# Pacing the table-fill DMAs of `FillRows` in `issue_part` and `issue`

A Trainium2 kernel in raw Bass, reviewed for correctness before it was run.

## The reference

~~~python
import numpy as np
import jax
import jax.numpy as jnp
def _softmax(x, axis=-1):
    return jax.nn.softmax(x, axis=axis)
def _gelu(x):
    return jax.nn.gelu(x, approximate=True)
def _silu(x):
    return jax.nn.silu(x)
def _sigmoid(x):
    return jax.nn.sigmoid(x)
def _layernorm(x, axis=-1, eps=1e-05):
    m = jnp.mean(x, axis=axis, keepdims=True)
    v = jnp.var(x, axis=axis, keepdims=True)
    return (x - m) / jnp.sqrt(v + eps)
def _scatter_add(tgt, idx, src, axis=0):
    return tgt.at[idx].add(src)
def _segment_sum(src, seg, n):
    return jax.ops.segment_sum(src, seg, n)
kernel_name = 'mk_gnn_resnorm_d4_gnn_r64_1f97db'
def setup_inputs(seed: int=0):
    np.random.seed(seed)
    _w = jnp.asarray
    def _rec_inputs():
        import jax
        import jax.numpy as jnp
        _gk = jax.random.key(seed)
        x = -0.0001006 + 1 * jax.random.normal(jax.random.fold_in(_gk, 1), (100000, 96), jnp.float32)
        src = jax.random.randint(jax.random.fold_in(_gk, 2), (50000,), 0, 100000, jnp.int32)
        dst = jnp.minimum((100000 * jax.random.uniform(jax.random.fold_in(_gk, 3), (50000,)) ** 2.0).astype(jnp.int32), 99999)
        _o = jnp.argsort(dst, stable=True)
        src = src[_o]
        dst = dst[_o]
        edge_weight1 = 0.000614103 + 0.999867 * jax.random.normal(jax.random.fold_in(_gk, 12), (50000, 1), jnp.float32)
        return (x, src, dst, edge_weight1)
    x, src, dst, edge_weight1 = _rec_inputs()
    def _L0_gnn_setup():
        import jax, jax.numpy as jnp
        import numpy as np
        K = 10
        ALPHA = 0.1
        BETA = 0.9
        N_NODES = 50000
        N_EDGES = 12500
        D_FEAT = 96
        key = jax.random.key(seed)
        k1, k2, k3 = jax.random.split(key, 3)
        x = jax.random.normal(k1, (N_NODES, D_FEAT), dtype=jnp.float32)
        row = jax.random.randint(k2, (N_EDGES,), 0, N_NODES, dtype=jnp.int64)
        col = jax.random.randint(k3, (N_EDGES,), 0, N_NODES, dtype=jnp.int64)
        edge_index = jnp.stack([row, col], axis=0)
        return {'x': x, 'edge_index': edge_index}
    _L0_gnn_all = _L0_gnn_setup()
    _L0_gnn_in = {k: v for k, v in _L0_gnn_all.items() if k in ()}
    del _L0_gnn_all
    def _L1_gnn_setup():
        import jax, jax.numpy as jnp
        import numpy as np
        N = 50000
        E = 12500
        C_IN = 96
        C_OUT = 96
        key = jax.random.key(seed)
        k1, k2, k3 = jax.random.split(key, 3)
        x = jax.random.normal(k1, (N, C_IN), dtype=jnp.float32)
        edge_index = jax.random.randint(k2, (2, E), 0, N, dtype=jnp.int64)
        W = jax.random.normal(k3, (C_IN, C_OUT), dtype=jnp.float32) / np.sqrt(C_IN)
        b = jnp.zeros((C_OUT,), dtype=jnp.float32)
        prelu_a = jnp.full((1,), 0.25, dtype=jnp.float32)
        return {'x': x, 'W': W, 'b': b, 'prelu_a': prelu_a, 'edge_index': edge_index}
    _L1_gnn_all = _L1_gnn_setup()
    _L1_gnn_in = {k: v for k, v in _L1_gnn_all.items() if k in ('W', 'b', 'prelu_a')}
    del _L1_gnn_all
    def _L2_gnn_setup():
        import jax, jax.numpy as jnp
        import numpy as np
        N, C, E = (50000, 96, 12500)
        SCALES = (2, 3, 4)
        BN_EPS = 1e-05
        def _cheb(x, prop, w, b):
            K = w.shape[0]
            Tx0 = x
            out = Tx0 @ w[0]
            if K > 1:
                Tx1 = prop(Tx0)
                out = out + Tx1 @ w[1]
                for k in range(2, K):
                    Tx2 = 2.0 * prop(Tx1) - Tx0
                    out = out + Tx2 @ w[k]
                    Tx0, Tx1 = (Tx1, Tx2)
            return out + b
        key = jax.random.key(seed)
        ks = jax.random.split(key, 16)
        inp = {'x': jax.random.normal(ks[0], (N, C), dtype=jnp.float32), 'edge_index': jax.random.randint(ks[1], (2, E), 0, N, dtype=jnp.int64)}
        s = 1.0 / np.sqrt(C)
        for i, k in enumerate(SCALES):
            inp[f'w{k}'] = jax.random.uniform(ks[2 + 2 * i], (k, C, C), jnp.float32, -s, s)
            inp[f'b{k}'] = jax.random.uniform(ks[3 + 2 * i], (C,), jnp.float32, -s, s)
        s3 = 1.0 / np.sqrt(3 * C)
        inp['attn_w'] = jax.random.uniform(ks[8], (3 * C, 3), jnp.float32, -s3, s3)
        inp['attn_b'] = jax.random.uniform(ks[9], (3,), jnp.float32, -s3, s3)
        inp['fus_w'] = jax.random.uniform(ks[10], (3 * C, C), jnp.float32, -s3, s3)
        inp['fus_b'] = jax.random.uniform(ks[11], (C,), jnp.float32, -s3, s3)
        inp['bn_gamma'] = jnp.ones((C,), jnp.float32)
        inp['bn_beta'] = jnp.zeros((C,), jnp.float32)
        return inp
    _L2_gnn_all = _L2_gnn_setup()
    _L2_gnn_in = {k: v for k, v in _L2_gnn_all.items() if k in ('w2', 'b2', 'w3', 'b3', 'w4', 'b4', 'attn_w', 'attn_b', 'fus_w', 'fus_b', 'bn_gamma', 'bn_beta')}
    del _L2_gnn_all
    def _L3_gnn_setup():
        import jax, jax.numpy as jnp
        import numpy as np
        N = 50000
        E = 12500
        C = 96
        def _lin_params(key, fan_in, fan_out):
            k1, k2 = jax.random.split(key)
            bound = 1.0 / np.sqrt(fan_in)
            W = jax.random.uniform(k1, (fan_in, fan_out), minval=-bound, maxval=bound, dtype=jnp.float32)
            b = jax.random.uniform(k2, (fan_out,), minval=-bound, maxval=bound, dtype=jnp.float32)
            return (W, b)
        def _gine_conv(x, src, dst, e, W1, b1, W2, b2):
            msg = jax.nn.relu(x[src] + e)
            agg = jax.ops.segment_sum(msg, dst, num_segments=x.shape[0])
            h = x + agg
            h = jax.nn.relu(h @ W1 + b1)
            h = jax.nn.relu(h @ W2 + b2)
            return h
        key = jax.random.key(seed)
        ks = jax.random.split(key, 10)
        x = jax.random.normal(ks[0], (N, C), dtype=jnp.float32)
        edge_index = jax.random.randint(ks[1], (2, E), 0, N, dtype=jnp.int64)
        edge_attr = jax.random.normal(ks[2], (E, 1), dtype=jnp.float32)
        W_l0, b_l0 = _lin_params(ks[3], 1, C)
        W_l1, b_l1 = _lin_params(ks[4], C, C)
        W00, b00 = _lin_params(ks[5], C, C)
        W01, b01 = _lin_params(ks[6], C, C)
        W10, b10 = _lin_params(ks[7], C, C)
        W11, b11 = _lin_params(ks[8], C, C)
        return {'x': x, 'edge_index': edge_index, 'edge_attr': edge_attr, 'W_l0': W_l0, 'b_l0': b_l0, 'W_l1': W_l1, 'b_l1': b_l1, 'W00': W00, 'b00': b00, 'W01': W01, 'b01': b01, 'W10': W10, 'b10': b10, 'W11': W11, 'b11': b11}
    _L3_gnn_all = _L3_gnn_setup()
    _L3_gnn_in = {k: v for k, v in _L3_gnn_all.items() if k in ('W_l0', 'b_l0', 'W_l1', 'b_l1', 'W00', 'b00', 'W01', 'b01', 'W10', 'b10', 'W11', 'b11')}
    del _L3_gnn_all
    return {'x': x, 'src': src, 'dst': dst, 'edge_weight1': edge_weight1, 'L1_gnn_W': _L1_gnn_in['W'], 'L1_gnn_b': _L1_gnn_in['b'], 'L1_gnn_prelu_a': _L1_gnn_in['prelu_a'], 'L2_gnn_w2': _L2_gnn_in['w2'], 'L2_gnn_b2': _L2_gnn_in['b2'], 'L2_gnn_w3': _L2_gnn_in['w3'], 'L2_gnn_b3': _L2_gnn_in['b3'], 'L2_gnn_w4': _L2_gnn_in['w4'], 'L2_gnn_b4': _L2_gnn_in['b4'], 'L2_gnn_attn_w': _L2_gnn_in['attn_w'], 'L2_gnn_attn_b': _L2_gnn_in['attn_b'], 'L2_gnn_fus_w': _L2_gnn_in['fus_w'], 'L2_gnn_fus_b': _L2_gnn_in['fus_b'], 'L2_gnn_bn_gamma': _L2_gnn_in['bn_gamma'], 'L2_gnn_bn_beta': _L2_gnn_in['bn_beta'], 'L3_gnn_W_l0': _L3_gnn_in['W_l0'], 'L3_gnn_b_l0': _L3_gnn_in['b_l0'], 'L3_gnn_W_l1': _L3_gnn_in['W_l1'], 'L3_gnn_b_l1': _L3_gnn_in['b_l1'], 'L3_gnn_W00': _L3_gnn_in['W00'], 'L3_gnn_b00': _L3_gnn_in['b00'], 'L3_gnn_W01': _L3_gnn_in['W01'], 'L3_gnn_b01': _L3_gnn_in['b01'], 'L3_gnn_W10': _L3_gnn_in['W10'], 'L3_gnn_b10': _L3_gnn_in['b10'], 'L3_gnn_W11': _L3_gnn_in['W11'], 'L3_gnn_b11': _L3_gnn_in['b11']}
def reference(x, src, dst, edge_weight1, L1_gnn_W, L1_gnn_b, L1_gnn_prelu_a, L2_gnn_w2, L2_gnn_b2, L2_gnn_w3, L2_gnn_b3, L2_gnn_w4, L2_gnn_b4, L2_gnn_attn_w, L2_gnn_attn_b, L2_gnn_fus_w, L2_gnn_fus_b, L2_gnn_bn_gamma, L2_gnn_bn_beta, L3_gnn_W_l0, L3_gnn_b_l0, L3_gnn_W_l1, L3_gnn_b_l1, L3_gnn_W00, L3_gnn_b00, L3_gnn_W01, L3_gnn_b01, L3_gnn_W10, L3_gnn_b10, L3_gnn_W11, L3_gnn_b11):
    import jax
    import jax.numpy as jnp
    def _L0_gnn_ref(x, edge_index):
        import jax, jax.numpy as jnp
        import numpy as np
        K = 10
        ALPHA = 0.1
        BETA = 0.9
        N_NODES = 50000
        N_EDGES = 12500
        D_FEAT = 96
        n = x.shape[0]
        row, col = (edge_index[0], edge_index[1])
        ones = jnp.ones((edge_index.shape[1],), dtype=x.dtype)
        deg_row = jnp.maximum(jax.ops.segment_sum(ones, row, num_segments=n), 1.0)
        deg_col = jnp.maximum(jax.ops.segment_sum(ones, col, num_segments=n), 1.0)
        w = jax.lax.rsqrt(deg_row[row] * deg_col[col])
        def spmm(feat):
            msg = feat[col] * w[:, None]
            return jax.ops.segment_sum(msg, row, num_segments=n)
        h = x
        out = h
        for _ in range(K):
            out = spmm(out) * BETA + h * ALPHA
        theta = BETA ** K + ALPHA * sum((BETA ** i for i in range(K)))
        return out / jnp.asarray(theta, dtype=x.dtype)
    def _L1_gnn_ref(x, W, b, prelu_a, edge_index):
        import jax, jax.numpy as jnp
        import numpy as np
        N = 50000
        E = 12500
        C_IN = 96
        C_OUT = 96
        n = x.shape[0]
        row, col = (edge_index[0], edge_index[1])
        loop = jnp.arange(n, dtype=edge_index.dtype)
        row = jnp.concatenate([row, loop])
        col = jnp.concatenate([col, loop])
        deg = jax.ops.segment_sum(jnp.ones_like(col, dtype=x.dtype), col, num_segments=n)
        dinv = jnp.where(deg > 0, jax.lax.rsqrt(deg), jnp.zeros_like(deg))
        norm = dinv[row] * dinv[col]
        h = x @ W
        msg = h[row] * norm[:, None]
        out = jax.ops.segment_sum(msg, col, num_segments=n) + b
        return jnp.where(out >= 0, out, prelu_a * out)
    def _L2_gnn_ref(x, edge_index, w2, b2, w3, b3, w4, b4, attn_w, attn_b, fus_w, fus_b, bn_gamma, bn_beta):
        import jax, jax.numpy as jnp
        import numpy as np
        N, C, E = (50000, 96, 12500)
        SCALES = (2, 3, 4)
        BN_EPS = 1e-05
        def _cheb(x, prop, w, b):
            K = w.shape[0]
            Tx0 = x
            out = Tx0 @ w[0]
            if K > 1:
                Tx1 = prop(Tx0)
                out = out + Tx1 @ w[1]
                for k in range(2, K):
                    Tx2 = 2.0 * prop(Tx1) - Tx0
                    out = out + Tx2 @ w[k]
                    Tx0, Tx1 = (Tx1, Tx2)
            return out + b
        n = x.shape[0]
        row, col = (edge_index[0], edge_index[1])
        deg = jax.ops.segment_sum(jnp.ones(row.shape[0], x.dtype), row, num_segments=n)
        dis = jnp.where(deg > 0, jax.lax.rsqrt(jnp.maximum(deg, 1.0)), 0.0)
        wn = -(dis[row] * dis[col])
        def prop(h):
            return jax.ops.segment_sum(wn[:, None] * h[row], col, num_segments=n)
        feats = [_cheb(x, prop, w2, b2), _cheb(x, prop, w3, b3), _cheb(x, prop, w4, b4)]
        concat = jnp.concatenate(feats, axis=1)
        scale_w = jax.nn.softmax(concat @ attn_w + attn_b, axis=1)
        fused = jnp.concatenate([feats[i] * scale_w[:, i:i + 1] for i in range(3)], axis=1)
        h = fused @ fus_w + fus_b
        mean = jnp.mean(h, axis=0)
        var = jnp.mean((h - mean) ** 2, axis=0)
        h = (h - mean) * jax.lax.rsqrt(var + BN_EPS) * bn_gamma + bn_beta
        return jax.nn.relu(h)
    def _L3_gnn_ref(x, edge_index, edge_attr, W_l0, b_l0, W_l1, b_l1, W00, b00, W01, b01, W10, b10, W11, b11):
        import jax, jax.numpy as jnp
        import numpy as np
        N = 50000
        E = 12500
        C = 96
        def _lin_params(key, fan_in, fan_out):
            k1, k2 = jax.random.split(key)
            bound = 1.0 / np.sqrt(fan_in)
            W = jax.random.uniform(k1, (fan_in, fan_out), minval=-bound, maxval=bound, dtype=jnp.float32)
            b = jax.random.uniform(k2, (fan_out,), minval=-bound, maxval=bound, dtype=jnp.float32)
            return (W, b)
        def _gine_conv(x, src, dst, e, W1, b1, W2, b2):
            msg = jax.nn.relu(x[src] + e)
            agg = jax.ops.segment_sum(msg, dst, num_segments=x.shape[0])
            h = x + agg
            h = jax.nn.relu(h @ W1 + b1)
            h = jax.nn.relu(h @ W2 + b2)
            return h
        src, dst = (edge_index[0], edge_index[1])
        e = jax.nn.relu(edge_attr @ W_l0 + b_l0) @ W_l1 + b_l1
        h = _gine_conv(x, src, dst, e, W00, b00, W01, b01)
        h = jax.nn.relu(h)
        h = _gine_conv(h, src, dst, e, W10, b10, W11, b11)
        h = jax.nn.relu(h)
        return h
    edge_index = jnp.stack([src, dst])
    x = _layernorm(x + _L0_gnn_ref(x, edge_index), axis=-1)
    x = _layernorm(x + _L1_gnn_ref(x, L1_gnn_W, L1_gnn_b, L1_gnn_prelu_a, edge_index), axis=-1)
    x = _layernorm(x + _L2_gnn_ref(x, edge_index, L2_gnn_w2, L2_gnn_b2, L2_gnn_w3, L2_gnn_b3, L2_gnn_w4, L2_gnn_b4, L2_gnn_attn_w, L2_gnn_attn_b, L2_gnn_fus_w, L2_gnn_fus_b, L2_gnn_bn_gamma, L2_gnn_bn_beta), axis=-1)
    x = _layernorm(x + _L3_gnn_ref(x, edge_index, edge_weight1, L3_gnn_W_l0, L3_gnn_b_l0, L3_gnn_W_l1, L3_gnn_b_l1, L3_gnn_W00, L3_gnn_b00, L3_gnn_W01, L3_gnn_b01, L3_gnn_W10, L3_gnn_b10, L3_gnn_W11, L3_gnn_b11), axis=-1)
    return x
_drawn_inputs = setup_inputs
def setup_inputs(seed=0):
    import zlib
    import numpy as np
    out = dict(_drawn_inputs(seed))
    spreads = {'L1_gnn_b': (0.0, 0.1), 'L2_gnn_bn_gamma': (1.0, 0.2), 'L2_gnn_bn_beta': (0.0, 0.1)}
    factors = {'edge_weight1': 3.53,
     'L2_gnn_b2': 5.921,
     'L2_gnn_b3': 6.239,
     'L2_gnn_b4': 3.812,
     'L2_gnn_attn_b': 5.706,
     'L2_gnn_fus_b': 8.0,
     'L3_gnn_W_l0': 3.534,
     'L3_gnn_b_l0': 3.115,
     'L3_gnn_b_l1': 7.647,
     'L3_gnn_b00': 8.0,
     'L3_gnn_b01': 7.748,
     'L3_gnn_b10': 3.487}
    for name, (base, spread) in spreads.items():
        noise = np.random.default_rng([zlib.crc32(name.encode()), seed]).standard_normal(out[name].shape)
        drawn = base * np.exp(spread * noise) if base else spread * noise
        out[name] = jnp.asarray(drawn.astype(out[name].dtype))
    for name, factor in factors.items():
        out[name] = (out[name] * factor).astype(out[name].dtype)
    return out
~~~

## The kernel before

This version passed the check below.

Parts that the change does not touch are left out, as marked.

~~~python
from contextlib import ExitStack
import concourse.bass as bass
from concourse import mybir
P = 128
C = 96
WIDE = C + 4
MIX = 3 * C + 4
GROUP = 14
QUADS = ((0, 4), (4, 4), (8, 4), (12, 2))
EDGE, RAW, WORK, AHEAD = 7, 8, 4, 5
PARTS = ((0, 4), (4, 3))
STEPS = EDGE + 1
NOWHERE = 1 << 20
K_HOPS, ALPHA, BETA = 10, 0.1, 0.9
THETA = BETA ** K_HOPS + ALPHA * sum(BETA ** i for i in range(K_HOPS))
LN_EPS = 1e-5
BN_EPS = 1e-5
ALU = mybir.AluOpType
ACT = mybir.ActivationFunctionType
F32 = mybir.dt.float32
BF16 = mybir.dt.bfloat16
I32 = mybir.dt.int32
AX_X = mybir.AxisListType.X
# ... lines 24 to 46 left out
class Phase:
    def __init__(self, nc, name, sems):
        self.nc, self.name, self.names = nc, name, sems
    def __enter__(self):
        self.stack = ExitStack()
        self.sems = {s: self.nc.alloc_semaphore(f"{self.name}_{s}") for s in self.names}
        return self
    def sbuf(self, name, shape, dtype=F32):
        return self.stack.enter_context(self.nc.sbuf_tensor(f"{self.name}_{name}", shape, dtype))
    def psum(self, name, shape, dtype=F32):
        return self.stack.enter_context(self.nc.psum_tensor(f"{self.name}_{name}", shape, dtype))
# ... lines 58 to 90 left out
def sort_edges(nc, k, name, fields, table, fills=None, maps=None):
    L, E, W = k.L, k.E, len(fields)
    inner, outer = L.bit_length() - 1, (P * L).bit_length() - 1
    full, rem = E // L, E % L
    sems = ["filled", "loaded", "own", "shown", "turned", "copied", "sorted", "stored"]
    with Phase(nc, name, sems + (fills.SEMS if fills else []) + (maps.SEMS if maps else [])) as ph:
        s = ph.sems
# ... lines 98 to 115 left out
        def _(sp):
# ... lines 117 to 128 left out
            for w in range(W):
                sp.dma_start(table[w, :].rearrange("(p t) -> p t", p=P), along[:, w, :])\
                  .then_inc(s["stored"], 16)
            sp.wait_ge(s["stored"], 16 * W)
        if fills or maps:
            @block.gpsimd
# ... lines 135 to 227 left out
class MapScatter:
    SEMS = ["map_made", "map_scattered"]
# ... lines 230 to 246 left out
class Side:
    def __init__(self, name, stack, nc, T):
        def sb(what, shape, dtype=F32):
            return stack.enter_context(nc.sbuf_tensor(f"{name}_{what}", shape, dtype))
# ... lines 251 to 262 left out
def load_side(nc, k, side, table, map_slot, weight=None):
    T = k.T
# ... lines 265 to 524 left out
class Finish:
    SEMS = []
# ... lines 527 to 549 left out
class Residual:
    SEMS = [f"residual{w}" for w in range(WORK)]
    LEAD = WORK - 1
# ... lines 553 to 581 left out
class Store(Finish):
    SEMS = [f"stored{w}" for w in range(WORK)] + Residual.SEMS
# ... lines 584 to 593 left out
    def sync(self, ph, sp, b):
# ... lines 595 to 597 left out
        sp.dma_start(self.out[:, b * EDGE:(b + 1) * EDGE, :], ph.edge["sums"][:, b % WORK, :, :])\
          .then_inc(ph.sems[f"stored{b % WORK}"], 16)
    def slot_free(self, ph, eng, b):
        if b >= WORK:
            eng.wait_ge(ph.sems[f"stored{b % WORK}"], b // WORK * 16)
    def vector(self, ph, dve, b):
        if self.residual:
# ... lines 605 to 609 left out
    def pool_end(self, ph, pool):
        s = ph.sems
        for w in range(WORK):
            pool.wait_ge(s[f"stored{w}"], 16 * (ph.edge["batches"] // WORK))
        pool.wait_ge(s["fixed"], 1)
        pool.indirect_dma_start(
# ... lines 616 to 618 left out
class Scatter(Finish):
    SEMS = [f"scattered{w}" for w in range(WORK)]
# ... lines 621 to 652 left out
    def slot_free(self, ph, eng, b):
        self.scatter_free(ph, eng, b)
class ScatterHop(Scatter):
    SEMS = Scatter.SEMS + Residual.SEMS
    def __init__(self, nc, k, out, residual):
        super().__init__(nc, k, out)
        self.residual = Residual(nc, k, residual)
    def buffers(self, ph, k):
        self.residual.buffers(ph)
    def sync_start(self, ph, sp):
        self.residual.sync_start(ph, sp)
    def sync(self, ph, sp, b):
        self.residual.sync(ph, sp, b)
    def vector(self, ph, dve, b):
        self.slot_free(ph, dve, b)
        self.residual.vector(ph, dve, b)
    def scalar(self, ph, act, b):
        pass
class MixHops(Scatter):
    SEMS = Scatter.SEMS + [f"hops{w}" for w in range(WORK)] + ["hop_turned", "hop_copied", "mixed", "mixed_out"]
    def __init__(self, nc, k, out, hop1, hop2, folded):
        super().__init__(nc, k, out)
        self.hops = [hop[0:k.EP, :].rearrange("(p t) c -> p t c", p=P) for hop in (hop1, hop2)]
        self.folded = folded
    def buffers(self, ph, k):
        self.loaded = ph.sbuf("hops", [P, WORK, 2, EDGE, C])
        self.turned = ph.sbuf("hops_turned", [C, 2, 3, P])
        self.mixed = ph.sbuf("mixed", [P, WORK, EDGE, MIX])
        self.fix_mixed = ph.sbuf("fix_mixed", [P, MIX])
        self.turning = ph.psum("turning", [C, 3, P])
        self.mixing = [ph.psum(f"mixing{n}", [P, 512]) for n in range(2)]
    def sync(self, ph, sp, b):
        s = ph.sems
        if b >= WORK:
            sp.wait_ge(s["mixed"], (b - WORK + 1) * EDGE)
        for j in range(2):
            sp.dma_start(self.loaded[:, b % WORK, j, :, :], self.hops[j][:, b * EDGE:(b + 1) * EDGE, :])\
              .then_inc(s[f"hops{b % WORK}"], 16)
    def tensor(self, ph, pe, b):
        nc, s, w = self.nc, ph.sems, b % WORK
        pe.wait_ge(s[f"hops{w}"], (b // WORK + 1) * 32)
        pe.wait_ge(s["copied"], (b + 1) * len(PARTS))
        def turn(t):
            if t:
                pe.wait_ge(s["hop_copied"], t)
            for j in range(3):
                source = self.loaded[:, w, j, t % EDGE, :] if j < 2 else ph.edge["sums"][:, w, t % EDGE, :]
                ins = nc.tensor.transpose(self.turning[:, j, :], source, self.k.ident[:, :])
            ins.then_inc(s["hop_turned"], 1)
        turn(b * EDGE)
        for t in range(b * EDGE, (b + 1) * EDGE):
            if t + 1 < (b + 1) * EDGE:
                turn(t + 1)
            else:
                pe.wait_ge(s["hop_copied"], t + 1)
            if t >= 2:
                pe.wait_ge(s["mixed_out"], t - 1)
            for j in range(3):
                ins = nc.tensor.matmul(self.mixing[t % 2][:, 0:MIX], self.turned[:, t % 2, j, :],
                                       self.folded[0:C, j + 1, :], start=(j == 0), stop=(j == 2))
            ins.then_inc(s["mixed"], 1)
    def tensor_end(self, ph, pe):
        nc, s = self.nc, ph.sems
        steps = EDGE * ph.edge["batches"]
        pe.wait_ge(s["fixed"], 1)
        nc.tensor.transpose(self.turning[:, 0, :], ph.edge["fix"][:, :], self.k.ident[:, :]).then_inc(s["hop_turned"], 1)
        pe.wait_ge(s["hop_copied"], steps + 1)
        nc.tensor.matmul(self.mixing[0][:, 0:MIX], self.turned[:, 0, 0, :], self.folded[0:C, 3, :],
                         start=True, stop=True).then_inc(s["mixed"], 1)
    def scalar(self, ph, act, b):
        super().scalar(ph, act, b)
        nc, s = self.nc, ph.sems
        self.scatter_free(ph, act, b)
        def copy(t):
            act.wait_ge(s["hop_turned"], t + 1)
            nc.scalar.activation(self.turned[:, t % 2, :, :], self.turning[:, :, :], ACT.Copy).then_inc(s["hop_copied"], 1)
        copy(b * EDGE)
        for t in range(b * EDGE, (b + 1) * EDGE):
            if t + 1 < (b + 1) * EDGE:
                copy(t + 1)
            act.wait_ge(s["mixed"], t + 1)
            nc.scalar.activation(self.mixed[:, b % WORK, t % EDGE, :], self.mixing[t % 2][:, 0:MIX], ACT.Copy)\
              .then_inc(s["mixed_out"], 1)
    def scalar_end(self, ph, act):
        nc, s = self.nc, ph.sems
        steps = EDGE * ph.edge["batches"]
        act.wait_ge(s["hop_turned"], steps + 1)
        nc.scalar.activation(self.turned[:, 0, 0, :], self.turning[:, 0, :], ACT.Copy).then_inc(s["hop_copied"], 1)
        act.wait_ge(s["mixed"], steps + 1)
        nc.scalar.activation(self.fix_mixed[:, :], self.mixing[0][:, 0:MIX], ACT.Copy).then_inc(s["mixed_out"], 1)
    def slot_free(self, ph, eng, b):
        if b >= WORK:
            eng.wait_ge(ph.sems["mixed"], (b - WORK + 1) * EDGE)
    def ready(self, ph, pool, b):
        pool.wait_ge(ph.sems["mixed_out"], (b + 1) * EDGE)
    def rows(self, ph, w, g):
        return self.mixed[:, w, g, :]
    def fix_rows(self, ph):
        return self.fix_mixed[:, :]
    def fix_ready(self, ph, pool):
        pool.wait_ge(ph.sems["mixed_out"], EDGE * ph.edge["batches"] + 1)
class WidenRows:
    SLOTS = 3
    SEMS = ["wide_made", "wide_loaded0", "wide_loaded1", "wide_loaded2", "wide_stored0", "wide_stored1", "wide_stored2"]
    def __init__(self, nc, k, x, out):
        self.nc, self.k, self.x, self.out = nc, k, x, out
    def buffers(self, ph):
        self.rows = ph.sbuf("wide_rows", [P, self.SLOTS, GROUP, WIDE])
        self.last = ph.sbuf("wide_last", [P, GROUP, WIDE])
    def pool(self, ph, pool):
        made = ph.sems["wide_made"]
        self.nc.gpsimd.memset(self.last[:, :, 0:C], 0.0).then_inc(made, 1)
        for c, value in enumerate((-1.0, 0.0, -1.0, 0.0)):
            self.nc.gpsimd.memset(self.rows[:, :, :, C + c:C + c + 1], value).then_inc(made, 1)
            self.nc.gpsimd.memset(self.last[:, :, C + c:C + c + 1], value).then_inc(made, 1)
    def issue(self, ph, sp):
        s, k, slots = ph.sems, self.k, self.SLOTS
        batches = k.NP // (P * GROUP) - 1
        sp.wait_ge(s["wide_made"], 9)
        def store(b):
            m = b % slots
            sp.wait_ge(s[f"wide_loaded{m}"], b // slots * 16 + 16)
            sp.dma_start(node_rows(self.out, b), flat(self.rows[:, m, :, :])).then_inc(s[f"wide_stored{m}"], 16)
        for b in range(batches):
            m = b % slots
            if b >= slots:
                sp.wait_ge(s[f"wide_stored{m}"], b // slots * 16)
            source = self.x[b * P * GROUP:(b + 1) * P * GROUP, :].rearrange("(p g) c -> p g c", g=GROUP)
            sp.dma_start(self.rows[:, m, :, 0:C], source).then_inc(s[f"wide_loaded{m}"], 16)
            if b:
                store(b - 1)
        store(batches - 1)
        for m in range(slots):
            sp.wait_ge(s[f"wide_stored{m}"], ((batches - 1 - m) // slots + 1) * 16)
        parts = partial_rows(k, self.x, self.last[:, :, 0:C], True)
        m = 0
        before = (batches - 1) // slots * 16 + 16
        for into, what in parts:
            sp.dma_start(into, what).then_inc(s["wide_loaded0"], 16)
        sp.wait_ge(s["wide_loaded0"], before + 16 * len(parts))
        sp.dma_start(node_rows(self.out, batches), flat(self.last[:, :, :])).then_inc(s["wide_stored0"], 16)
        sp.wait_ge(s["wide_stored0"], before + 16)
class FillRows:
    SEMS = ["fill_made", "fill_stored"]
    def __init__(self, nc, fills):
        self.nc, self.fills = nc, fills
    def buffers(self, ph):
        self.tiles = []
        for n, (table, values) in enumerate(self.fills):
            rows = table.shape[0] // P
            per = max(d for d in range(1, rows + 1) if rows % d == 0 and d * table.shape[1] <= 4096)
            self.tiles.append((ph.sbuf(f"fill{n}", [P, per, table.shape[1]]), per, rows // per, values))
    def pool(self, ph, pool):
        for tile, per, times, values in self.tiles:
            for c, value in enumerate(values):
                whole = tile[:, :, :] if len(values) == 1 else tile[:, :, c:c + 1]
                self.nc.gpsimd.memset(whole, value).then_inc(ph.sems["fill_made"], 1)
    def issue_part(self, ph, sp, part, parts):
        if part == 0:
            sp.wait_ge(ph.sems["fill_made"], sum(len(values) for _, values in self.fills))
        for (table, _), (tile, per, times, _) in zip(self.fills, self.tiles):
            for m in range(part * times // parts, (part + 1) * times // parts):
                sp.dma_start(table[m * per * P:(m + 1) * per * P, :].rearrange("(p t) c -> p t c", p=P),
                             tile[:, :, :]).then_inc(ph.sems["fill_stored"], 16)
    def wait(self, ph, sp):
        sp.wait_ge(ph.sems["fill_stored"], 16 * sum(times for _, _, times, _ in self.tiles))
    def issue(self, ph, sp):
        stored = ph.sems["fill_stored"]
        sp.wait_ge(ph.sems["fill_made"], sum(len(values) for _, values in self.fills))
        n = 0
        for (table, _), (tile, per, times, _) in zip(self.fills, self.tiles):
            for m in range(times):
                sp.dma_start(table[m * per * P:(m + 1) * per * P, :].rearrange("(p t) c -> p t c", p=P),
                              tile[:, :, :]).then_inc(stored, 16)
                n += 16
        sp.wait_ge(stored, n)
def norm_buffers(ph):
    return (ph.sbuf("stats", [P, GROUP, 6]), ph.sbuf("moments", [P, 2, GROUP, 2]),
            ph.sbuf("spread", [P, 2, GROUP]), ph.sbuf("inverse", [P, 2, GROUP]), ph.sbuf("shift", [P, 2, GROUP]),
            ph.sbuf("varied", [P, 2, GROUP]))
NORM_SEMS = ["moments", "spread", "inverted", "coefficients", "normed"]
def norm_moments(nc, ph, dve, own, bufs, rows, h):
    stats, moments, deviation, inverse, shift, varied = bufs
    for g in range(GROUP):
        own.step(nc.vector.bn_stats(stats[:, g, :], rows[:, g, :]))
    own.wait()
    dve.nop(nofuse=True)
    for g in range(GROUP):
        own.step(nc.vector.bn_aggr(moments[:, h, g, :], stats[:, g, :]))
    own.wait()
    nc.vector.tensor_scalar(varied[:, h, :], moments[:, h, :, 1], LN_EPS, None, ALU.add).then_inc(ph.sems["moments"], 1)
def norm_coefficients(nc, ph, dve, bufs, b, h):
    s = ph.sems
    stats, moments, deviation, inverse, shift, varied = bufs
    dve.wait_ge(s["moments"], b + 1)
    dve.wait_ge(s["spread"], b + 1)
    nc.vector.reciprocal(inverse[:, h, :], deviation[:, h, :]).then_inc(s["inverted"], 1)
    dve.wait_ge(s["inverted"], b + 1)
    nc.vector.scalar_tensor_tensor(shift[:, h, :], moments[:, h, :, 0], -1.0, inverse[:, h, :],
                                   ALU.mult, ALU.mult).then_inc(s["coefficients"], 1)
def norm_root(nc, ph, act, bufs, b, h):
    act.wait_ge(ph.sems["moments"], b + 1)
    nc.scalar.activation(bufs[2][:, h, :], bufs[5][:, h, :], ACT.Sqrt).then_inc(ph.sems["spread"], 1)
def norm_apply(nc, ph, act, bufs, rows, out, b, h, part=(0, GROUP)):
    act.wait_ge(ph.sems["coefficients"], b + 1)
    if part[0] == 0 and out.shape[-1] > C:
        nc.scalar.activation(out[:, :, C:WIDE], rows[:, :, C:WIDE], ACT.Copy)
    for g in range(*part):
        ins = nc.scalar.activation(out[:, g, 0:C], rows[:, g, 0:C], ACT.Identity,
                                   bias=bufs[4][:, h, g:g + 1], scale=bufs[3][:, h, g:g + 1])
    if part[1] == GROUP:
        ins.then_inc(ph.sems["normed"], 1)
def prepare(nc, k, src, dst):
    with Phase(nc, "prepare", ["own", "rooted", "degrees"]) as ph:
        s = ph.sems
        T = k.T
        deg = ph.sbuf("deg", [P, 2 * T + 2])
        root = ph.sbuf("root", [P, 2 * T + 2])
        inv = ph.sbuf("inv", [P, 2 * T + 2])
        of = [slice(0, T), slice(T, 2 * T), slice(2 * T, 2 * T + 1), slice(2 * T + 1, 2 * T + 2)]
        block = ph.block()
        @block.vector
        def _(dve):
            own = Order(dve, s["own"])
            own.step(nc.vector.tensor_scalar(deg[:, of[0]], src.degree[:, :], 1.0, None, ALU.max))
            own.step(nc.vector.tensor_scalar(deg[:, of[1]], dst.degree[:, :], 1.0, None, ALU.add))
            own.step(nc.vector.tensor_scalar(deg[:, of[2]], src.fix_degree[:, :], 1.0, None, ALU.max))
            own.step(nc.vector.tensor_scalar(deg[:, of[3]], dst.fix_degree[:, :], 1.0, None, ALU.add))
            own.wait()
            dve.sem_inc(s["degrees"], 1)
            dve.wait_ge(s["rooted"], 1)
            own.step(nc.vector.reciprocal(inv[:, :], root[:, :]))
            own.wait()
            own.step(nc.vector.tensor_copy(k.s_hop[:, :], inv[:, of[0]]))
            own.step(nc.vector.tensor_scalar(k.s_first[:, :], inv[:, of[0]], ALPHA, None, ALU.mult))
            own.step(nc.vector.tensor_scalar(k.s_second[:, :], inv[:, of[0]], 1.0 / ALPHA, None, ALU.mult))
            own.step(nc.vector.tensor_copy(k.s_gcn[:, :], inv[:, of[1]]))
            own.step(nc.vector.tensor_copy(k.fix_hop[:, 0:1], inv[:, of[2]]))
            own.step(nc.vector.tensor_scalar(k.fix_hop[:, 1:2], inv[:, of[2]], ALPHA, None, ALU.mult))
            own.step(nc.vector.tensor_scalar(k.fix_hop[:, 2:3], inv[:, of[2]], 1.0 / ALPHA, None, ALU.mult))
            own.step(nc.vector.tensor_copy(k.fix_gcn[:, :], inv[:, of[3]]))
            own.wait()
        @block.scalar
        def _(act):
            act.wait_ge(s["degrees"], 1)
            nc.scalar.activation(root[:, :], deg[:, :], ACT.Sqrt).then_inc(s["rooted"], 1)
def find_rows(nc, k, name, index, met):
    with Phase(nc, name, ["own"]) as ph:
        lost = ph.sbuf("lost", [P, k.T])
        nowhere = ph.sbuf("nowhere", [P, 1])
        block = ph.block()
        @block.vector
        def _(dve):
            own = Order(dve, ph.sems["own"])
            own.step(nc.vector.tensor_scalar(nowhere[:, :], k.lane[:, :], float(k.EP + P + 1), None, ALU.add))
            own.wait()
            own.step(nc.vector.tensor_scalar(lost[:, :], met, 0.0, nowhere[:, 0:1], ALU.is_lt, ALU.mult))
            own.wait()
            own.step(nc.vector.tensor_tensor(index[:, :], met, lost[:, :], ALU.add))
            own.wait()
def prepare_cheb(nc, k, met):
    with Phase(nc, "prepare_cheb", ["own", "rooted", "degrees"]) as ph:
        s = ph.sems
        T = k.T
        deg = ph.sbuf("deg", [P, T])
        root = ph.sbuf("root", [P, T])
        inv = ph.sbuf("inv", [P, T])
        has = ph.sbuf("has", [P, T])
        block = ph.block()
        @block.vector
        def _(dve):
            own = Order(dve, s["own"])
            own.step(nc.vector.tensor_scalar(deg[:, :], met[:, :, 1], 1.0, None, ALU.max))
            own.step(nc.vector.tensor_scalar(has[:, :], met[:, :, 1], 0.0, None, ALU.is_gt))
            own.wait()
            dve.sem_inc(s["degrees"], 1)
            dve.wait_ge(s["rooted"], 1)
            own.step(nc.vector.reciprocal(inv[:, :], root[:, :]))
            own.wait()
            own.step(nc.vector.tensor_tensor(k.w_cheb[:, :], inv[:, :], has[:, :], ALU.mult))
            own.wait()
            own.step(nc.vector.scalar_tensor_tensor(k.w_cheb2[:, :], k.w_cheb[:, :], -1.0, k.w_cheb[:, :],
                                                    ALU.mult, ALU.mult))
            own.wait()
        @block.scalar
        def _(act):
            act.wait_ge(s["degrees"], 1)
            nc.scalar.activation(root[:, :], deg[:, :], ACT.Sqrt).then_inc(s["rooted"], 1)
class Features:
    SEMS = ["f_loaded", "f_turned", "f_relu", "f_product", "f_biased", "f_stored0", "f_stored1"]
    def __init__(self, nc, k, W0, b0, W1, b1, out):
        self.nc, self.k, self.sources = nc, k, (W0, b0, W1, b1)
        self.out = out.rearrange("(p t) c -> p t c", p=P)
        self.pairs = k.T // (2 * GROUP)
    def buffers(self, ph):
        self.w0, self.c0 = ph.sbuf("f_w0", [C, 1]), ph.sbuf("f_c0", [C, 1])
        self.w1, self.c1 = ph.sbuf("f_w1", [C, C]), ph.sbuf("f_c1", [P, C])
        self.hidden = ph.sbuf("f_hidden", [C, 2, 4, P])
        self.made = ph.sbuf("f_made", [P, 2, GROUP, C])
        self.turned = [ph.psum(f"f_turned{n}", [C, 4, P]) for n in range(2)]
        self.product = [ph.psum(f"f_product{n}", [P, 4, C]) for n in range(2)]
    def sync_setup(self, ph, sp):
        W0, b0, W1, b1 = self.sources
        loaded = ph.sems["f_loaded"]
        with self.nc.allow_non_contiguous_dma(reason="one column of 96"):
            sp.dma_start(self.w0[:, :], W0.rearrange("o c -> c o")).then_inc(loaded, 16)
            sp.dma_start(self.c0[:, :], b0.rearrange("(c o) -> c o", o=1)).then_inc(loaded, 16)
        sp.dma_start(self.w1[:, :], W1).then_inc(loaded, 16)
        sp.dma_start(self.c1[:, :], row_of(b1)).then_inc(loaded, 16)
    def store(self, ph, sp, b, h):
        sp.wait_ge(ph.sems["f_biased"], b * 4 + 4)
        sp.dma_start(self.out[:, bass.ds(b * GROUP, GROUP), :], self.made[:, h, :, :]).then_inc(ph.sems[f"f_stored{h}"], 16)
    def sync_end(self, ph, sp):
        for h in range(2):
            sp.wait_ge(ph.sems[f"f_stored{h}"], 16 * self.pairs)
    def vector_setup(self, ph, dve):
        dve.wait_ge(ph.sems["f_loaded"], 64)
    def vector(self, ph, dve, b):
        nc, s, h = self.nc, ph.sems, b % 2
        if b >= 2:
            dve.wait_ge(s[f"f_stored{h}"], b // 2 * 16)
        for q, (g0, n) in enumerate(QUADS):
            dve.wait_ge(s["f_product"], b * 4 + q + 1)
            nc.vector.tensor_tensor(self.made[:, h, g0:g0 + n, :], self.product[q % 2][:, 0:n, :],
                                    self.c1[:, :].unsqueeze(1).to_broadcast([P, n, C]), ALU.add).then_inc(s["f_biased"], 1)
    def scalar_setup(self, ph, act):
        act.wait_ge(ph.sems["f_loaded"], 64)
    def scalar(self, ph, act, b):
        s = ph.sems
        for q, (g0, n) in enumerate(QUADS):
            at = b * 4 + q
            act.wait_ge(s["f_turned"], at + 1)
            if at >= 2:
# ... lines 986 to 1013 left out
def fold_weights(nc, k, w, b, attn_w, attn_b, fus_w, fus_b, folded):
# ... lines 1015 to 1020 left out
    with Phase(nc, "fold", ["loaded", "own", "turned", "copied", "combined", "multiplied", "folded"]) as ph:
# ... lines 1022 to 1049 left out
        def _(dve):
# ... lines 1051 to 1059 left out
            for j in range(4):
# ... lines 1061 to 1063 left out
                for i in here:
                    parts = terms[j, i]
                    a, fa = parts[0]
                    own.step(nc.vector.tensor_scalar(left[:, j % 3, i, 0:C], flat[:, slot[i, a], :], fa, None, ALU.mult))
                    for a, fa in parts[1:]:
                        own.wait()
                        own.step(nc.vector.scalar_tensor_tensor(left[:, j % 3, i, 0:C], flat[:, slot[i, a], :], fa,
# ... lines 1071 to 1074 left out
                M = C + 1 if j == 0 else C
# ... lines 1076 to 1083 left out
        def _(pe):
# ... lines 1085 to 1089 left out
            for j in range(4):
# ... lines 1091 to 1094 left out
                M = C + 1 if j == 0 else C
# ... lines 1096 to 1102 left out
class NodePass:
# ... lines 1104 to 1107 left out
    SEMS = []
# ... lines 1109 to 1145 left out
def run_node_pass(nc, k, d, beside=()):
# ... lines 1147 to 1154 left out
    with Phase(nc, d.name, names + d.SEMS + [n for job in beside for n in job.SEMS]) as ph:
        s = ph.sems
        arrived = (s["in0"], s["in1"])
        left = (s["out0"], s["out1"])
        ph.tiles = {n: ph.sbuf(n, [P, 2, GROUP, cols]) for n, _, cols in d.loads + d.late}
        ph.wide_rows = ph.sbuf("rows", [P, 2, GROUP, d.out_width])
        ph.rows = ph.wide_rows[:, :, :, 0:C]
# ... lines 1162 to 1167 left out
        if multiplies:
            K = d.weights.shape[0]
# ... lines 1170 to 1180 left out
        def _(sp):
            n_setup = d.setup_sync(ph, sp)
            assert n_setup == d.n_setup
            def body(i, first, last):
                for h in range(2):
# ... lines 1186 to 1191 left out
                    for n, table, cols in d.loads:
                        if table.shape[0] == k.N and last and h == 1:
                            sp.wait_ge(s["cleared"], 1)
                            parts = partial_rows(k, table, ph.tiles[n][:, h, :, :], True)
                            for m, (into, what) in enumerate(parts):
                                sp.dma_start(into, what).then_inc(arrived[h], 16)
                        else:
                            src = whole_table(k, table) if table.shape[0] == k.N else table
                            sp.dma_start(flat(ph.tiles[n][:, h, :, :]), node_rows(src, b)).then_inc(arrived[h], 16)
                    if d.late and not first:
                        sp.wait_ge(s["late_used"], b - 1)
                    for n, table, cols in d.late:
                        sp.dma_start(flat(ph.tiles[n][:, h, :, :]), node_rows(table, b)).then_inc(s[f"late{h}"], 16)
                    if d.also is not None and not (first and h == 0):
                        store_second(b - 1, 1 - h)
# ... lines 1207 to 1215 left out
        def _(pool):
# ... lines 1217 to 1221 left out
            def body(i, first, last):
                for h in range(2):
# ... lines 1224 to 1227 left out
                    if d.out_table.shape[0] == k.N and last and h == 1:
                        for into, what in partial_rows(k, d.out_table, tile[:, h, :, :], False):
                            pool.dma_start(into, what).then_inc(k.stored if d.final else left[h], 16)
                    else:
                        table = whole_table(k, d.out_table) if d.out_table.shape[0] == k.N else d.out_table
# ... lines 1233 to 1237 left out
            if d.final:
                start = k.NP - P * GROUP
                pool.wait_ge(k.stored, 32 if (k.N - start) % GROUP else 16)
        @block.vector
        def _(dve):
# ... lines 1243 to 1247 left out
            def start(i, h, first, last):
                b = i * 2 + h
                extra = 0
                for n, table, cols in d.loads:
                    if table.shape[0] == k.N and last and h == 1:
                        if not first:
                            dve.wait_ge(s["used"], b - 1)
                        nc.vector.memset(ph.tiles[n][:, h, :, :], 0.0).then_inc(s["cleared"], 1)
                        extra = len(partial_rows(k, table, ph.tiles[n][:, h, :, :], True)) - 1
                dve.wait_ge(arrived[h], i * (16 * per_block) + 16 * (per_block + extra))
                if not multiplies and not first:
# ... lines 1259 to 1309 left out
        def _(act):
# ... lines 1311 to 1326 left out
            def activate(i, h, q, first):
# ... lines 1328 to 1332 left out
                nc.scalar.activation(hidden_rows[:, q % 2, 0:n, :], hidden[q % 2][:, 0:n, :], ACT.Relu,
                                     bias=d.hidden[1][:, 0:1]).then_inc(s["activated"], 1)
            def norm(h, b, part):
                if part[0] == 0:
                    act.wait_ge(s["freed"], b + 1)
                norm_apply(nc, ph, act, ph.norm, ph.wide_rows[:, h], ph.normed[:, h], b, h, part)
            def body(i, first, last):
                for h in range(2):
# ... lines 1341 to 1466 left out
class StartPass(NodePass):
# ... lines 1468 to 1471 left out
    def before(self, ph, dve, own, i, h, first):
        nc, rows, x = self.nc, ph.rows[:, h, :, :], ph.tiles["x"]
        own.step(nc.vector.tensor_copy(ph.wide_rows[:, h, :, C:WIDE], x[:, h, :, C:WIDE]))
        own.step(nc.vector.tensor_scalar(rows, x[:, h, :, 0:C], 1.0 + ALPHA / THETA, None, ALU.mult))
        own.wait()
        own.step(nc.vector.scalar_tensor_tensor(rows, ph.tiles["sums"][:, h, :, :], 1.0 / THETA, rows,
                                                ALU.mult, ALU.add))
        own.wait()
        dve.sem_inc(ph.sems["used"], 1)
class GcnPass(NodePass):
# ... lines 1482 to 1499 left out
    def before(self, ph, dve, own, i, h, first):
        nc, x, sums = self.nc, ph.tiles["x"], ph.tiles["sums"]
        own.step(nc.vector.tensor_scalar(self.degree[:, :], x[:, h, :, C + 3], 1.0, None, ALU.add))
        own.wait()
# ... lines 1504 to 1513 left out
    def after(self, ph, dve, own, i, h, first, last):
# ... lines 1515 to 1519 left out
        own.wait()
        own.step(nc.vector.tensor_tensor(rows, rows, ph.tiles["skip"][:, h, :, 0:C], ALU.add))
        own.step(nc.vector.tensor_copy(ph.wide_rows[:, h, :, C:WIDE], ph.tiles["skip"][:, h, :, C:WIDE]))
        own.wait()
        dve.sem_inc(ph.sems["late_used"], 1)
class ChebPass(NodePass):
    norm, n_setup, final, width, freed_by_turn = False, 0, False, MIX, True
    SEMS = ["scored", "exponent", "shaped", "squared", "counted"]
# ... lines 1528 to 1532 left out
    def buffers(self, ph):
        ph.given = ph.tiles["x"][:, :, :, 0:C]
        self.root = ph.sbuf("root", [P, 2, GROUP])
        self.factor = ph.sbuf("factor", [P, 2, GROUP])
        self.has = ph.sbuf("has", [P, GROUP])
        self.score = ph.sbuf("score", [P, 2, GROUP, 3])
        self.most = ph.sbuf("most", [P, GROUP])
        self.part = ph.sbuf("part", [P, GROUP, C])
        self.square = ph.sbuf("square", [P, 2, GROUP, C])
        self.valid = ph.sbuf("valid", [P, GROUP])
        self.total = ph.psum("total", [1, 512])
    def before(self, ph, dve, own, i, h, first):
        nc, s = self.nc, ph.sems
        b = i * 2 + h
        own.step(nc.vector.tensor_scalar(self.factor[:, h, :], ph.tiles["x"][:, h, :, C + 1], 1.0, None, ALU.max))
        own.step(nc.vector.tensor_scalar(self.has[:, :], ph.tiles["x"][:, h, :, C + 1], 0.0, -1.0, ALU.is_gt, ALU.mult))
        own.wait()
        dve.sem_inc(s["given"], 1)
# ... lines 1551 to 1555 left out
    def take(self, ph, dve, own, i, h, q, first, product, g, n):
        mixed = ph.tiles["mixed"]
        return self.nc.vector.scalar_tensor_tensor(mixed[:, h, g, :], mixed[:, h, g, :], self.factor[:, h, g:g + 1],
                                                   product[:, 0, 0:MIX], ALU.mult, ALU.add)
    def after(self, ph, dve, own, i, h, first, last):
        nc, s, mixed, rows = self.nc, ph.sems, ph.tiles["mixed"], ph.rows[:, h, :, :]
        b = i * 2 + h
        score = self.score[:, h, :, :]
# ... lines 1564 to 1578 left out
        for n in (1, 2):
            own.step(nc.vector.tensor_tensor(self.part[:, :, :], mixed[:, h, :, n * C:(n + 1) * C],
                                             spread(score[:, :, n], C), ALU.mult))
            own.wait()
            own.step(nc.vector.tensor_tensor(rows, rows, self.part[:, :, :], ALU.add))
            own.wait()
        dve.sem_inc(s["late_used"], 1)
# ... lines 1586 to 1613 left out
class NormPass(NodePass):
# ... lines 1615 to 1618 left out
    def before(self, ph, dve, own, i, h, first):
        nc, rows, mid = self.nc, ph.rows[:, h, :, :], ph.tiles["h"][:, h, :, :]
        wide = lambda n: self.co[:, n, :].unsqueeze(1).to_broadcast([P, GROUP, C])
        own.step(nc.vector.tensor_tensor(mid, mid, wide(0), ALU.mult))
        own.wait()
        own.step(nc.vector.tensor_tensor(mid, mid, wide(1), ALU.add))
        own.wait()
        own.step(nc.vector.scalar_tensor_tensor(rows, mid, 0.0, ph.tiles["x"][:, h, :, 0:C], ALU.max, ALU.add))
        own.wait()
        dve.sem_inc(ph.sems["used"], 1)
class GinePass(NodePass):
# ... lines 1630 to 1652 left out
    def before(self, ph, dve, own, i, h, first):
        sums = ph.tiles["sums"]
        self.nc.vector.tensor_tensor(ph.given[:, h, :, :], sums[:, h, :, :], ph.tiles["x"][:, h, :, :], ALU.add)\
            .then_inc(ph.sems["given"], 1)
        dve.wait_ge(ph.sems["given"], i * 2 + h + 1)
# ... lines 1658 to 1661 left out
    def after(self, ph, dve, own, i, h, first, last):
        nc, rows = self.nc, ph.rows[:, h, :, :]
        dve.wait_ge(ph.sems["taken"], i * 8 + h * 4 + 4)
        if self.skip is not None:
            own.step(nc.vector.scalar_tensor_tensor(rows, rows, 0.0, ph.tiles["skip"][:, h, :, :], ALU.max, ALU.add))
            own.wait()
            dve.sem_inc(ph.sems["late_used"], 1)
# ... lines 1669 to 1720 left out
class Resident:
    def __init__(self, nc, stack, N, E):
# ... lines 1723 to 1730 left out
        def sb(what, shape, dtype=F32):
            return stack.enter_context(nc.sbuf_tensor(what, shape, dtype))
# ... lines 1733 to 1755 left out
        self.stored = nc.alloc_semaphore("output_stored")
def graph_layers(nc, out, x, src, dst, edge_weight, W, b, slope, w2, b2, w3, b3, w4, b4, attn_w, attn_b,
                 fus_w, fus_b, gamma, beta, W_l0, b_l0, W_l1, b_l1, W00, b00, W01, b01, W10, b10, W11, b11):
    with ExitStack() as stack:
        k = Resident(nc, stack, x.shape[0], src.shape[0])
        by_src, by_dst = Side("src", stack, nc, k.T), Side("dst", stack, nc, k.T)
        def table(name, rows, cols):
            return nc.dram_tensor(name, (rows, cols), F32, kind="Internal").ap()
        EP, NP = k.EP, k.NP
# ... lines 1765 to 1813 left out
_INS = ["x", "src", "dst", "edge_weight1", "L1_gnn_W", "L1_gnn_b", "L1_gnn_prelu_a", "L2_gnn_w2", "L2_gnn_b2",
# ... lines 1815 to 1818 left out
def kernel(**inputs):
# ... lines 1820 to 1825 left out
    for name in _INS:
        a = _np.ascontiguousarray(inputs[name])
        arrays[f"in_{name}_dram"] = a
        args.append(nc.dram_tensor(f"in_{name}_dram", a.shape, _mybir.dt.from_np(a.dtype), kind="ExternalInput").ap())
    out = nc.dram_tensor("out_0_dram", arrays["in_x_dram"].shape, F32, kind="ExternalOutput").ap()
# ... lines 1831 to 1834 left out
~~~

## The change

`FillRows` writes constant rows into DRAM tables from small SBUF tiles, using many DMAs issued from the sync engine beside other work. The change keeps these fills from piling up in the DMA queues. A later part of `issue_part` starts only when the earlier parts have been stored, and `issue` keeps a short window of stores outstanding. The data written and the final waits stay as they were.

~~~diff
--- before.py
+++ after.py
@@ -809,8 +809,10 @@
                 self.nc.gpsimd.memset(whole, value).then_inc(ph.sems["fill_made"], 1)
     def issue_part(self, ph, sp, part, parts):
         if part == 0:
             sp.wait_ge(ph.sems["fill_made"], sum(len(values) for _, values in self.fills))
+        else:
+            sp.wait_ge(ph.sems["fill_stored"], 16 * sum(part * times // parts for _, _, times, _ in self.tiles))
         for (table, _), (tile, per, times, _) in zip(self.fills, self.tiles):
             for m in range(part * times // parts, (part + 1) * times // parts):
                 sp.dma_start(table[m * per * P:(m + 1) * per * P, :].rearrange("(p t) c -> p t c", p=P),
                              tile[:, :, :]).then_inc(ph.sems["fill_stored"], 16)
@@ -821,8 +823,10 @@
         sp.wait_ge(ph.sems["fill_made"], sum(len(values) for _, values in self.fills))
         n = 0
         for (table, _), (tile, per, times, _) in zip(self.fills, self.tiles):
             for m in range(times):
+                if n >= 32:
+                    sp.wait_ge(stored, n - 16)
                 sp.dma_start(table[m * per * P:(m + 1) * per * P, :].rearrange("(p t) c -> p t c", p=P),
                               tile[:, :, :]).then_inc(stored, 16)
                 n += 16
         sp.wait_ge(stored, n)
~~~

## The check

The check is the build for the chip, then a run in the instruction-level simulator with its race detector on. The run must end, and the outputs must be finite and agree with the reference within bounds. The ways it can end:

A. it passes
B. a data race: two accesses to the same memory (SBUF, PSUM or DRAM) that nothing orders, a PSUM bank conflict among them
C. a semaphore race: a wait that different increments can meet, or an increment or clear that is not ordered with a wait and can change what the wait sees
D. deadlock or hang: instructions wait on each other for ever, whether the build finds the cycle, the simulator stops, or the run times out
E. NaN or inf turns up in an output or on the way
F. wrong values: finite, but they differ from the reference by more than the check allows
G. a read of memory that was never written or still holds another tile's data, or an access out of bounds
H. the build refuses the kernel: no space, an operand or instruction that the hardware rules do not allow, or a check of the builder such as low-precision accumulation
I. the chip stops the program with an error

## The review, before the run

**Data paths.** Each fill tile is written only by the GpSimd memsets, which increment `fill_made`. Both methods still wait for `sum(len(values) for _, values in self.fills)` before the first DMA. After that the tile is only read. Destinations `table[m * per * P:(m + 1) * per * P, :]` are disjoint for each `m`, and the slices are unchanged. The new waits protect no buffer, so no stale read, uninitialised read or wrong value can come from them.

**`issue_part`, counts.** Part `q` issues `m` from `q * times // parts` to `(q + 1) * times // parts`. Before part `part`, each table has therefore issued exactly `part * times // parts` DMAs of 16. The new wait is 16 times the sum of those, which is everything outstanding on `fill_stored`. Only all of those DMAs together can meet it. If `times < parts`, the value may repeat or be 0, which is harmless. `wait` still asks for the full total. This half is sound if the parts run in order within one phase; `wait` already assumes one phase, because it uses that phase's semaphore.

**Deadlock.** Neither new wait asks for more than has been issued. The DMAs already queued need nothing further from the sync engine, so they complete. The sync engine is only delayed.

**`issue`, counts.** This place deserves the least trust. `n` counts increments already issued, and the wait is for one DMA fewer:

`if n >= 32:` / `sp.wait_ge(stored, n - 16)`

Take a node table of 96 columns. The table padded to batches of 128 * 14 rows has 56 batches, or 100352 rows, if `NP` is the smallest such multiple. Then `rows` is 784. The largest divisor `d` with `d * 96 <= 4096` is 28, so `times` is 28.

- `m = 0`: n is 0, there is no wait, and DMA 0 is issued.
- `m = 1`: n is 16, there is no wait, and DMA 1 is issued.
- `m = 2`: n is 32, and the wait is for 16 while DMAs 0 and 1 are both outstanding on `fill_stored`.

No wait orders the increments of DMA 0 before those of DMA 1. The value 16 can come from DMA 0 alone or from a mixture of their per-engine increments. The Trainium skill's DMA page states that completion is not FIFO per issuing engine. It also says that two DMAs in flight on one semaphore can fill each other's count, so each in-flight slot should have its own semaphore. At `m = 3` the wait is for 32 with three DMAs issued, and the ambiguity continues on every trip.

The rest of the visible kernel avoids this form. `WidenRows` has `wide_stored0..2`, with one DMA outstanding on each. `Store` has `stored{w}`, `Features` has `f_stored{h}`, and `MixHops` loads two DMAs on `hops{w}` and waits for both (`* 32`). Where several DMAs share a semaphore, as with `stored` in `sort_edges` (`16 * W`), the wait takes all of them. The old `issue` waited only for the final `n`, which was also unambiguous.

The fill is harmless in data terms whichever DMA meets the wait. A detector that examines waits themselves would still refuse it, since different increments can meet the same wait.

**What remains open.** The callers are not shown. If `issue` were unused, or called with at most two DMAs in all, the new wait would never be emitted. `FillRows` shares the `buffers`/`pool`/`issue` interface with `WidenRows`, so a live caller is likely. The 4096 limit suggests tables that need several DMAs. Three single-DMA tables would also reach the wait.

**Other checks.** There are no new allocations, shapes, PSUM accesses or numerics. The final `sp.wait_ge(stored, n)` still covers every DMA.

Chances: A 25%, B 2%, C 68%, D 2%, E 0.5%, F 0.5%, G 0.5%, H 1%, I 0.5%.

Forecast: C.

## The result

The version failed with a semaphore race.

~~~text
SemaphoreRace: SP (I-1751) waits for semaphore $110 sort_dst_fill_stored >= 16, which can be met by SP (I-1748) (incremented it to 16) and also by SP (I-1749) (incremented it to 32): on hardware the wait may pass after either.
~~~

## The repair

A later version passed the same check. Against the failing version:

~~~diff
--- before.py
+++ after.py
@@ -818,20 +818,20 @@
                              tile[:, :, :]).then_inc(ph.sems["fill_stored"], 16)
     def wait(self, ph, sp):
         sp.wait_ge(ph.sems["fill_stored"], 16 * sum(times for _, _, times, _ in self.tiles))
     def issue(self, ph, sp):
         stored = ph.sems["fill_stored"]
         sp.wait_ge(ph.sems["fill_made"], sum(len(values) for _, values in self.fills))
         n = 0
         for (table, _), (tile, per, times, _) in zip(self.fills, self.tiles):
             for m in range(times):
-                if n >= 32:
-                    sp.wait_ge(stored, n - 16)
+                if n:
+                    sp.wait_ge(stored, n)
                 sp.dma_start(table[m * per * P:(m + 1) * per * P, :].rearrange("(p t) c -> p t c", p=P),
                               tile[:, :, :]).then_inc(stored, 16)
                 n += 16
         sp.wait_ge(stored, n)
 def norm_buffers(ph):
     return (ph.sbuf("stats", [P, GROUP, 6]), ph.sbuf("moments", [P, 2, GROUP, 2]),
             ph.sbuf("spread", [P, 2, GROUP]), ph.sbuf("inverse", [P, 2, GROUP]), ph.sbuf("shift", [P, 2, GROUP]),
             ph.sbuf("varied", [P, 2, GROUP]))
 NORM_SEMS = ["moments", "spread", "inverted", "coefficients", "normed"]
~~~

## Why

The fault is the pair of lines added to `issue`: `if n >= 32:` followed by `sp.wait_ge(stored, n - 16)`. In this loop `n` is 16 times the number of DMAs already issued, counted across all tables. The wait therefore asks for one DMA fewer than are in flight or done, and all of them increment the one semaphore `fill_stored`.

Counting the trips gives the message.

- First DMA: `n` is 0, there is no wait, and the DMA will add 16.
- Second DMA: `n` is 16, there is no wait, and it will add another 16.
- Before the third DMA: `n` is 32, so the sync engine waits for 16.

At that wait two DMAs can be outstanding and no wait stands between them. The tool names exactly this value, `sort_dst_fill_stored >= 16`, and two instructions that can meet it. One "incremented it to 16" and the other "incremented it to 32". In `issue` the expression `n - 16` equals 16 only when `n` is 32, so the two instructions are the first and second fill DMAs of the `sort_dst` phase. The simulator counted all the increments of the first before those of the second, but no wait in the program fixes that. A pass of the wait therefore does not say which DMA has landed. Any later trip would have the same ambiguity (32 with three issued, and so on), but the tool's message names only the first.

The added `else` branch of `issue_part` is not the cause. Its wait asks for 16 times the sum of `part * times // parts`, which is every DMA that earlier parts issued, so only all of them together can meet it. If that value were 16, just one DMA would have been issued before it, and a second could not be in flight. The repair leaves this branch alone and passes, which agrees.

The repair replaces the two lines in `issue` with `if n:` and `sp.wait_ge(stored, n)`. Each trip now waits for every increment issued so far, and at any moment at most one fill DMA of `issue` is outstanding. Each wait can be met only by the last DMA issued. That cures the ambiguity rather than hiding it, but it costs the window: fills in `issue` now run one at a time. The version before the change had no wait inside the loop and also passed, so neither form was needed for correct data.

A window of two could be kept with two semaphores chosen by the parity of the DMA, as `WidenRows` does with `wide_stored0` to `wide_stored2`. That form for `FillRows` is not run. The evidence does not show how many tables and DMAs the `sort_dst` phase fills beyond the three trips implied, nor what the serialisation costs in time.

## On a chip

Probably only the checker objects here: the fill tile is not rewritten by any shown line after the memsets, the destinations are disjoint, and the final `sp.wait_ge(stored, n)` covers every DMA, so an early pass would change only the pacing. The ambiguity itself is real on the chip, because the Trainium skill's page "DMA: Bandwidth & Descriptors" says that completion is not FIFO per issuing engine and that two DMAs in flight on one semaphore can fill each other's count. This rests on the code and that page; no chip run is shown.

## The review in hindsight

The review named the fault, the place and the letter. The step that decided it was the trace of the third trip: "n is 32, and the wait is for 16 while DMAs 0 and 1 are both outstanding on `fill_stored`". That is the value and the pair of increments in the tool's message. It also separated the two halves of the change correctly, by showing that the wait in `issue_part` takes everything outstanding while the one in `issue` leaves one DMA out. The repair confirms that split.

It was also right to keep harm to data apart from the verdict of the checker, and so not to drop the finding because the tile is read only.

The worked example with 96 columns and 28 DMAs stands for a table whose use is not shown. The argument did not depend on it, since `n` runs across tables and any three fill DMAs in `issue` reach the wait. The remaining 25% for a pass came from callers that are left out above, which was a fair reserve.

## What to carry to other kernels

When a change adds a throttle to a DMA loop, compare each wait value with the number of increments already issued on that semaphore. If the wait asks for less than all of them, and for more than earlier waits have already established, while more than one DMA may be unfinished, different DMAs can meet it, and the race detector can refuse it even when no data depends on it, as it did here. Two forms to check for are a wait for the whole count, and a semaphore for each in-flight slot with at most one DMA outstanding on it.
